# A change to a kernel

A Trainium2 kernel in Tile. Each change is traced through the code before it is run; then its result is given, and at the end why.

## The inputs

From the reference program:

~~~python
kernel_name = 'mk_adj_preln_d2_adj_512_771476'
def setup_inputs(seed: int = 0):
    np.random.seed(seed)
    _w = jnp.asarray
    def _rec_inputs():
        import jax
        import jax.numpy as jnp
        _gk = jax.random.key(seed)
        x = -0.0003929 + 0.9999 * jax.random.normal(jax.random.fold_in(_gk, 1), (64, 256, 512), jnp.float32)
        _a = jax.random.bernoulli(jax.random.fold_in(_gk, 2), 0.015625, (64, 256, 256))
        _a = jnp.logical_or(_a, jnp.eye(256, dtype=bool))
        _af = _a.astype(jnp.float32)
        _af = _af * jax.random.uniform(jax.random.fold_in(_gk, 3), (64, 256, 256), jnp.float32, 0.05, 1)
        adj = _af
        return x, adj
    x, adj = _rec_inputs()
    def _L0_gnn_setup():
        import jax, jax.numpy as jnp
        import numpy as np
        EPS = 1e-06
        key = jax.random.key(seed)
        k1, k2, k3 = jax.random.split(key, 3)
        B, N, F, O = (8, 4096, 512, 512)
        x = jax.random.normal(k1, (B, N, F), dtype=jnp.float32)
        adj = jax.random.uniform(k2, (B, N, N), dtype=jnp.float32)
        W = jax.random.normal(k3, (O, 2 * F), dtype=jnp.float32) * (1.0 / np.sqrt(2 * F))
        return {'x': x, 'adj': adj, 'W': W}
    _L0_gnn_all = _L0_gnn_setup()
    _L0_gnn_in = {k: v for k, v in _L0_gnn_all.items() if k in ('W', )}
    del _L0_gnn_all
    def _L1_gnn_setup():
        import jax, jax.numpy as jnp
        import numpy as np
        B, N, DIN, DOUT, K = (4, 2048, 512, 512, 3)
        key = jax.random.key(seed)
        ks = jax.random.split(key, 8)
        X = jax.random.normal(ks[0], (B, N, DIN), dtype=jnp.float32)
        A = jax.random.uniform(ks[1], (B, N, N), dtype=jnp.float32)
        Wv = jax.random.normal(ks[2], (DIN, DOUT), dtype=jnp.float32) * 0.02
        bv = jax.random.normal(ks[3], (DOUT,), dtype=jnp.float32) * 0.02
        aw = jax.random.normal(ks[4], (2 * DOUT, 1), dtype=jnp.float32) * 0.05
        ab = jax.random.normal(ks[5], (1,), dtype=jnp.float32) * 0.05
        Wk = jax.random.normal(ks[6], (K, DIN, DOUT), dtype=jnp.float32) * 0.02
        bk = jax.random.normal(ks[7], (K, DOUT), dtype=jnp.float32) * 0.02
        return {'X': X, 'A': A, 'Wv': Wv, 'bv': bv, 'aw': aw, 'ab': ab, 'Wk': Wk, 'bk': bk}
    _L1_gnn_all = _L1_gnn_setup()
    _L1_gnn_in = {k: v for k, v in _L1_gnn_all.items() if k in ('Wv', 'bv', 'aw', 'ab', 'Wk', 'bk', )}
    del _L1_gnn_all
    return {
        "x": x,
        "adj": adj,
        "L0_gnn_W": _L0_gnn_in["W"],
        "L1_gnn_Wv": _L1_gnn_in["Wv"],
        "L1_gnn_bv": _L1_gnn_in["bv"],
        "L1_gnn_aw": _L1_gnn_in["aw"],
        "L1_gnn_ab": _L1_gnn_in["ab"],
        "L1_gnn_Wk": _L1_gnn_in["Wk"],
        "L1_gnn_bk": _L1_gnn_in["bk"],
    }
~~~

## The kernel

This version passes the check below.

~~~python
from contextlib import ExitStack
import concourse.bass as bass
import concourse.tile as tile
from concourse import mybir
from concourse.masks import make_identity
from concourse._compat import with_exitstack
FP = mybir.dt.float32
BF = mybir.dt.bfloat16
AF = mybir.ActivationFunctionType
ALU = mybir.AluOpType
AX = mybir.AxisListType
P = 128
Q = 32
LN_EPS = 1e-5
DEG_EPS = 1e-6
SUM_EPS = 1e-12
SLOPE = 0.2
def bcast(ap, offset, n):
    return bass.AP(tensor=ap.tensor, offset=ap.offset + offset, ap=[[0, P], [1, n]])
@with_exitstack
def gnn_two_layers(ctx: ExitStack, tc: tile.TileContext, x, adj, w0, wv, bv, aw, ab, wk, bk, out):
    nc = tc.nc
    G, N, F = x.shape
    NC, FC, NW = N // P, F // P, wk.shape[0]
    assert N == NC * P and F == FC * P == 512 and NC == 2 and NW == 3
    half = F // 2
    HW = half + 2
    const = ctx.enter_context(tc.tile_pool(name="const", bufs=1))
    loads = ctx.enter_context(tc.tile_pool(name="loads", bufs=3))
    early = ctx.enter_context(tc.tile_pool(name="early", bufs=2))
    small = ctx.enter_context(tc.tile_pool(name="small", bufs=4))
    dram = ctx.enter_context(tc.tile_pool(name="dram", bufs=2, space=bass.MemoryType.DRAM))
    X, A = {}, {}
    def load(g, what):
        if what is X:
            X[g] = loads.tile([P, NC, F], FP, name="x")
            nc.sync.dma_start(X[g], x[g].rearrange("(c p) f -> p c f", p=P))
        else:
            A[g] = loads.tile([P, NC, N], FP, name="a", bufs=4)
            nc.sync.dma_start(A[g], adj[g].rearrange("(c p) j -> p c j", p=P))
    names = ("b11", "b21", "b22", "t1", "t2", "t3", "t4")
    def forms(name, width):
        return {k: const.tile([P, FC // 2, width], FP, name=f"{name}_{k}") for k in names}
    B0, B1, B2 = forms("l0", F), forms("l1", F), forms("l1s", HW)
    bk_sb = const.tile([P, F], FP, name="bk_sb")
    c0 = const.tile([P, 1], FP, name="c0")
    ident = const.tile([P, P], FP, name="ident")
    mhalf = const.tile([P, NC], FP, name="mhalf")
    zero = const.tile([P, F], BF, name="zero")
    def combine(b, b12):
        nc.vector.tensor_sub(b["t1"], b12, b["b11"])
        yield
        nc.vector.tensor_sub(b["t2"], b["b22"], b["t1"])
        yield
        nc.vector.tensor_sub(b["t3"], b["b22"], b12)
        yield
        nc.vector.tensor_sub(b["t4"], b["b21"], b["t2"])
        yield
    def weights_l0(w0_sb, sp, spp):
        b12 = sp.tile([P, FC // 2, F], FP, name="l0_b12")
        for oc in range(FC):
            for side in range(2):
                pt = spp.tile([P, FC, P], FP, name="tr")
                for k in range(FC):
                    kc = side * FC + k
                    nc.tensor.transpose(pt[:, k, :], w0_sb[oc][:, kc * P : (kc + 1) * P], ident)
                put = nc.scalar.copy if side else nc.vector.tensor_copy
                for kh, to in enumerate((b12, B0["b22"]) if side else (B0["b11"], B0["b21"])):
                    put(to[:, :, oc * P : (oc + 1) * P], pt[:, 2 * kh : 2 * kh + 2, :])
        for _ in combine(B0, b12):
            pass
    def flipped_on_pe(src, width, pool, spp, name):
        t = pool.tile([P, width // P, P, NC], FP, name=name, bufs=1)
        for c in range(NC):
            pt = spp.tile([P, FC, P], FP, name="tr")
            for k in range(width // P):
                nc.tensor.transpose(pt[:, k, :], src[:, c, k * P : (k + 1) * P], ident)
            (nc.scalar.copy if c else nc.vector.tensor_copy)(t[:, :, :, c], pt[:, : width // P, :])
        return t
    def weights_l1():
        aw_sb, *wv_sb, b12 = (work.tile([P, 2, F], FP, name=n, bufs=3 if n == "x1" else 1) for n in ("x1", "u", "o", "q1"))
        b12s = work.tile([P, NC, 2, HW], FP, name="e", bufs=2).rearrange("p c s w -> p (c s) w")[:, : FC // 2, :]
        scr, bv_sb = (work.tile([P, F], FP, name=n) for n in ("z0", "z1"))
        biases = [work.tile([P, F], FP, name=n) for n in ("m16_1", "m167_1", "tt")]
        vc = small.tile([P, 2, FC], FP, name="vc", bufs=1)
        cc = small.tile([P, 2], FP, name="cc", bufs=1)
        ab_sb = small.tile([P, 1], FP, name="ab_sb", bufs=1)
        src = [wk[k].rearrange("(h c p) o -> h p c o", p=P, h=2) for k in range(NW)]
        nc.sync.dma_start(aw_sb.rearrange("p s f -> p (s f)"), bcast(aw, 0, 2 * F))
        for h in range(2):
            nc.sync.dma_start(wv_sb[h], wv.rearrange("(h c p) o -> h p c o", p=P, h=2)[h])
        yield
        halves = ((b12s, 0, 1), (B2["b22"], 1, 1), (B2["b11"], 0, 0), (B2["b21"], 1, 0))
        for to, kh, col in halves:
            nc.sync.dma_start(to[:, :, :half], src[0][kh][:, :, col * half : (col + 1) * half])
            nc.gpsimd.memset(to[:, :, half + 1], 0.0)
        yield
        for to, k, kh in ((b12, 2, 0), (B1["b22"], 2, 1), (B1["b11"], 1, 0), (B1["b21"], 1, 1)):
            nc.sync.dma_start(to, src[k][kh])
        yield
        for c in range(FC):
            for s in range(2):
                nc.vector.scalar_tensor_tensor(scr, wv_sb[c // 2][:, c % 2, :], 1.0, aw_sb[:, s, :], op0=ALU.mult,
                                               op1=ALU.mult, accum_out=vc[:, s, c : c + 1])
            yield
        for to, kh, col in halves:
            nc.vector.tensor_copy(to[:, :, half], vc[:, col, 2 * kh : 2 * kh + 2])
        yield
        yield from combine(B2, b12s)
        nc.sync.dma_start(bv_sb, bcast(bv, 0, F))
        nc.sync.dma_start(ab_sb, bcast(ab, 0, 1))
        for k in range(NW):
            nc.sync.dma_start(biases[k], bcast(bk, k * F, F))
        yield
        for s in range(2):
            nc.vector.scalar_tensor_tensor(scr, bv_sb, 1.0, aw_sb[:, s, :], op0=ALU.mult, op1=ALU.mult,
                                           accum_out=cc[:, s : s + 1])
        nc.vector.scalar_tensor_tensor(c0, cc[:, 0:1], cc[:, 1:2], ab_sb, op0=ALU.add, op1=ALU.add)
        yield
        yield from combine(B1, b12)
        nc.vector.tensor_add(bk_sb, biases[0], biases[1])
        nc.vector.tensor_add(bk_sb, bk_sb, biases[2])
        yield
    def norm_relu(src, to):
        stats = small.tile([P, NC, 6], FP, name="stats")
        mv = small.tile([P, NC, 2], FP, name="mv")
        for c in range(NC):
            nc.vector.bn_stats(stats[:, c, :], src[:, c, :])
            nc.vector.bn_aggr(mv[:, c, :], stats[:, c, :])
            if c == 0:
                yield
        ve = small.tile([P, NC], FP, name="ve")
        nc.gpsimd.tensor_scalar(ve, mv[:, :, 1], LN_EPS, None, op0=ALU.add)
        rstd = small.tile([P, NC], FP, name="rstd")
        nc.gpsimd.tensor_tensor(rstd, ve, mhalf, op=ALU.pow)
        yield
        nmr = small.tile([P, NC], FP, name="nmr")
        nc.vector.scalar_tensor_tensor(nmr, mv[:, :, 0], -1.0, rstd, op0=ALU.mult, op1=ALU.mult)
        for c in range(NC):
            nc.scalar.activation(to[:, c, :], src[:, c, :], AF.Relu, bias=nmr[:, c : c + 1],
                                 scale=rstd[:, c : c + 1])
            yield
    class Flip:
        def __init__(self, width, name):
            self.width, self.name = width, name
            self.turned = early.tile([P, width // Q, Q, NC], FP, name=f"turned{width}", bufs=2 if width == N else 1)
            self.d = dram.tile([width, P // Q, Q * NC], FP, name="d" + name)
        def turn(self, src, c=slice(None)):
            nc.vector.transpose(self.turned.rearrange("p b r c -> p c b r")[:, c],
                                src.rearrange("p c (b s) -> p c b s", s=Q)[:, c])
        def put(self):
            for q in range(P // Q):
                nc.sync.dma_start(self.d[:, q, :].rearrange("(b s) m -> s b m", s=Q),
                                  self.turned[q * Q : (q + 1) * Q].rearrange("p b r c -> p b (r c)"))
        def get(self, pool, bufs=1):
            t = pool.tile([P, self.width // P, P, NC], FP, name=self.name, bufs=bufs)
            nc.sync.dma_start(t.rearrange("p k n c -> p k (n c)"),
                              self.d.rearrange("(k p) q m -> p k (q m)", p=P))
            return t
    def blocks(ht, pool, name, bufs=1):
        a11, a12, a21, a22 = (ht[:, 2 * k : 2 * k + 2, :, c] for c in range(2) for k in range(2))
        s1, s2, s3, s4 = (pool.tile([P, 2, P], FP, name=f"{name}_s{i}", bufs=bufs) for i in range(1, 5))
        nc.gpsimd.tensor_add(s1, a21, a22)
        nc.gpsimd.tensor_sub(s2, s1, a11)
        nc.gpsimd.tensor_sub(s3, a11, a21)
        nc.gpsimd.tensor_sub(s4, a12, s2)
        return a11, a12, a22, s1, s2, s3, s4
    def matmul(ps, lhs, rhs, start, stop):
        nc.tensor.matmul(ps, lhs, rhs, start=start, stop=stop, skip_group_check=True)
    def seven(a, b, banks, width, name, c12, c22, c11=None, c21=None):
        a11, a12, a22, s1, s2, s3, s4 = a
        p, r, d = (bank[:, :width] for bank in banks)
        def add(ps, lhs, rhs, start=False):
            for k in range(FC // 2):
                matmul(ps, lhs[:, k, :], rhs[:, k, :], start and k == 0, k == FC // 2 - 1)
        add(p, a11, b["b11"], True)
        nc.scalar.copy(r, p)
        yield
        add(p, s2, b["t2"])
        nc.scalar.copy(d, p)
        m16 = work.tile([P, width], FP, name=f"m16_{name}")
        nc.scalar.copy(m16, p)
        yield
        add(r, a12, b["b21"])
        if c11 is not None:
            nc.scalar.copy(c11, r)
        yield
        add(d, s3, b["t3"])
        m167 = work.tile([P, width], FP, name=f"m167_{name}")
        nc.scalar.copy(m167, d)
        yield
        add(p, s1, b["t1"], True)
        nc.vector.tensor_add(c22, p, m167)
        yield
        add(d, a22, b["t4"])
        if c21 is not None:
            nc.scalar.copy(c21, d)
        yield
        add(p, s4, b["b22"])
        nc.vector.tensor_add(c12, p, m16)
        yield
    def spread(accs, lt, rhs):
        for k in reversed(range(NC)):
            for c in range(NC):
                matmul(accs[c], lt[:, k, :, c], rhs[:, k, :], False, k == 0)
            yield
    H0T, ANT, X1, H1T, E, TT, Q1, SJI = ({} for _ in range(8))
    def scaled(a):
        deg = small.tile([P, NC], FP, name="deg")
        nc.vector.tensor_reduce(deg, a, AX.X, ALU.add)
        rdeg = small.tile([P, NC], FP, name="rdeg")
        nc.vector.tensor_scalar_max(deg, deg, DEG_EPS)
        nc.vector.reciprocal(rdeg, deg)
        an = early.tile([P, NC, N], FP, name="an", bufs=2)
        for c in range(NC):
            nc.scalar.mul(an[:, c, :], a[:, c, :], rdeg[:, c : c + 1])
        return an
    def prepare(g):
        h = early.tile([P, NC, F], FP, name="h", bufs=1)
        yield from norm_relu(X[g], h)
        flip = Flip(F, "h0t")
        flip.turn(h, 0)
        yield
        flip.turn(h, 1)
        flip.put()
        yield
        an = scaled(A[g])
        yield
        flip_a = Flip(N, "ant")
        flip_a.turn(an)
        flip_a.put()
        yield
        ht = flip.get(early)
        yield
        H0T[g] = blocks(ht, early, "h0t")
        yield
        ANT[g] = flip_a.get(early)
        yield
    def layer0(g):
        q = work.tile([P, NC, F], FP, name="q0")
        yield from seven(H0T.pop(g), B0, banks0, F, "0", q[:, 0, :], q[:, 1, :])
        steps = spread(banks0[1:], ANT.pop(g), q)
        next(steps)
        yield
        next(steps)
        x, x1 = X.pop(g), work.tile([P, NC, F], FP, name="x1", bufs=3)
        for c in range(NC):
            nc.vector.scalar_tensor_tensor(x1[:, c, :], banks0[1 + c], 0.0, x[:, c, :], op0=ALU.max, op1=ALU.add)
        X1[g] = x1
        yield
    def turn1(g):
        h = early.tile([P, NC, F], FP, name="h", bufs=1)
        yield from norm_relu(X1[g], h)
        flip = Flip(F, "h1t")
        flip.turn(h, 0)
        yield
        flip.turn(h, 1)
        flip.put()
        yield
        ht = flip.get(work, 2)
        yield
        H1T[g] = blocks(ht, work, "h1t", 2)
        yield
    def own(g):
        e = E[g] = work.tile([P, NC, 2, HW], FP, name="e", bufs=2)
        yield from seven(H1T[g], B2, [banks0[0]] + banks2, HW, "s", e[:, 0, 1, :], e[:, 1, 1, :],
                         e[:, 0, 0, :], e[:, 1, 0, :])
        sj = small.tile([P, NC], FP, name="sj")
        nc.vector.tensor_copy(sj, e[:, :, 0, half])
        si = small.tile([P, 2, NC], FP, name="si")
        nc.vector.tensor_scalar(si[:, 0, :], e[:, :, 1, half], c0, None, op0=ALU.add)
        nc.vector.tensor_scalar(si[:, 1, :], si[:, 0, :], SLOPE, None, op0=ALU.mult)
        SJI[g] = sj, si
        yield
    def transition(g):
        sj, si = SJI.pop(g)
        d = dram.tile([P, NC], FP, name="ds")
        nc.sync.dma_start(d, sj)
        yield
        row = work.tile([P, P, NC], FP, name="row")
        nc.sync.dma_start(row.rearrange("p n c -> p (n c)"),
                          d.rearrange("p c -> (p c)").rearrange("(o n) -> o n", o=1).to_broadcast([P, N]))
        yield
        z = [work.tile([P, NC, N], FP, name=f"z{i}") for i in range(2)]
        for i, scale in enumerate((1.0, SLOPE)):
            for c in range(NC):
                nc.scalar.activation(z[i][:, c, :].rearrange("p (c n) -> p c n", c=NC),
                                     row.rearrange("p n c -> p c n"), AF.Exp, bias=si[:, i, c : c + 1], scale=scale)
            yield
        nc.vector.tensor_max(z[0], z[0], z[1])
        yield
        tot = small.tile([P, NC], FP, name="tot")
        for c in range(NC):
            nc.vector.scalar_tensor_tensor(z[1][:, c, :], z[0][:, c, :], 1.0, A[g][:, c, :], op0=ALU.mult,
                                           op1=ALU.mult, accum_out=tot[:, c : c + 1])
        del A[g]
        yield
        rtot = small.tile([P, NC], FP, name="rtot")
        nc.vector.tensor_scalar(tot, tot, SUM_EPS, None, op0=ALU.add)
        nc.vector.reciprocal(rtot, tot)
        t = early.tile([P, NC, N], FP, name="an", bufs=2)
        for c in range(NC):
            nc.scalar.mul(t[:, c, :], z[1][:, c, :], rtot[:, c : c + 1])
        yield
        flip = Flip(N, "tt")
        flip.turn(t)
        flip.put()
        yield
        TT[g] = flip.get(work)
        yield
    def pair(g):
        q = Q1[g] = work.tile([P, NC, F], FP, name="q1")
        yield from seven(H1T.pop(g), B1, banks1, F, "1", q[:, 0, :], q[:, 1, :])
    def twice(g):
        e, tt, x1, q = E.pop(g), TT.pop(g), X1.pop(g), Q1.pop(g)
        def seed(c):
            nc.vector.tensor_add(banks1[c].rearrange("p (s f) -> p s f", s=2), e[:, c, :, :half],
                                 bk_sb.rearrange("p (s f) -> p s f", s=2))
        u = work.tile([P, NC, F], FP, name="u")
        steps = spread(banks1[1:], tt, q)
        seed(0)
        next(steps)
        yield
        next(steps)
        for c in range(NC):
            nc.scalar.copy(u[:, c, :], banks1[1 + c])
        yield
        seed(1)
        yield
        o = work.tile([P, NC, F], FP, name="o")
        for c in range(NC):
            for k in range(NC):
                matmul(banks1[c], tt[:, k, :, c], u[:, k, :], False, k == NC - 1)
            nc.vector.scalar_tensor_tensor(o[:, c, :], banks1[c], 0.0, x1[:, c, :], op0=ALU.max, op1=ALU.add)
            yield
        nc.sync.dma_start(out[g].rearrange("(c p) f -> p c f", p=P), o)
        yield
    def loads_of(g):
        for what in (X, A):
            load(g, what)
            yield
    def first(sp, spp):
        load(0, X)
        w0_sb = [sp.tile([P, 2 * F], FP, name=f"w0_sb{oc}") for oc in range(FC)]
        for oc in range(FC):
            nc.sync.dma_start(w0_sb[oc], w0[oc * P : (oc + 1) * P, :])
        load(0, A)
        for what in (X, A):
            load(1, what)
        make_identity(nc, ident)
        nc.gpsimd.memset(mhalf, -0.5)
        nc.gpsimd.memset(zero, 0.0)
        h = early.tile([P, NC, F], FP, name="h", bufs=1)
        for _ in norm_relu(X[0], h):
            pass
        H0T[0] = blocks(flipped_on_pe(h, F, early, spp, "h0t"), early, "h0t")
        weights_l0(w0_sb, sp, spp)
        ANT[0] = flipped_on_pe(scaled(A[0]), N, early, spp, "ant")
    TURN = ("EWU NL NEU mUIWL NL NNU NEL EWNU EUL ENL ENL EWP WNL L IO MP MO MP WO MP EMO NMP WO WP O WO MOP")
    LAST = "mEU UE UO UO U UO P O EEP O EEP O EEP OOO eP E eP P u ue ueu eu uep ep ep ep ep p p V V V V V V"
    def run(order, pieces):
        for step in order.replace(" ", ""):
            next(pieces.get(step, iter(())), None)
    with tc.manual_schedule(engines={getattr(mybir.EngineType, e) for e in ("PE", "DVE", "Activation", "Pool", "SP")}):
        with tc.tile_pool(name="setup", bufs=1) as sp, \
                tc.tile_pool(name="setup_ps", bufs=3, space=bass.MemoryType.PSUM) as spp:
            first(sp, spp)
        work = ctx.enter_context(tc.tile_pool(name="work", bufs=1))
        psum = ctx.enter_context(tc.tile_pool(name="psum", bufs=1, space=bass.MemoryType.PSUM))
        banks0 = [psum.tile([P, F], FP, name=f"bank0_{i}") for i in range(3)]
        banks1 = [psum.tile([P, F], FP, name=f"bank1_{i}") for i in range(3)]
        banks2 = [psum.tile([P, F], FP, name=f"bank2_{i}") for i in range(2)]
        for bank in banks0[1:] + banks1[1:] + banks2:
            nc.tensor.matmul(bank, zero[:, :P], zero, start=True, stop=True)
        norms, w = {}, weights_l1()
        for g in range(G):
            norms[g] = turn1(g)
            run(TURN, {"I": loads_of(g + 2) if g + 2 < G else iter(()), "N": prepare(g + 1) if g + 1 < G else iter(()),
                       "L": layer0(g), "M": norms[g], "W": w,
                       **({"m": norms.pop(g - 1), "O": own(g - 1)} if g > 0 else {}),
                       **({"E": transition(g - 2), "P": pair(g - 2)} if g > 1 else {}),
                       **({"U": twice(g - 3)} if g > 2 else {})})
        run(LAST, {"m": norms.pop(G - 1), "U": twice(G - 3), "E": transition(G - 2), "P": pair(G - 2),
                   "O": own(G - 1), "u": twice(G - 2), "e": transition(G - 1), "p": pair(G - 1), "V": twice(G - 1)})
_INS = ["x", "adj", "L0_gnn_W", "L1_gnn_Wv", "L1_gnn_bv", "L1_gnn_aw", "L1_gnn_ab", "L1_gnn_Wk", "L1_gnn_bk"]
_OUTS = [((64, 256, 512), "float32")]
def kernel(**inputs):
    import numpy as _np
    import concourse.bacc as _bacc
    import concourse.tile as _tile
    from concourse import mybir as _mybir
    from concourse.bass_utils import run_bass_kernel_spmd as _run
    nc = _bacc.Bacc("TRN2", target_bir_lowering=False, num_devices=1)
    arrays, args = {}, []
    for name in _INS:
        a = _np.ascontiguousarray(inputs[name])
        arrays[f"in_{name}_dram"] = a
        args.append(nc.dram_tensor(f"in_{name}_dram", a.shape, _mybir.dt.from_np(a.dtype), kind="ExternalInput").ap())
    for i, (shape, dtype) in enumerate(_OUTS):
        dt = _mybir.dt.from_np(_np.dtype(dtype))
        args.append(nc.dram_tensor(f"out_{i}_dram", shape, dt, kind="ExternalOutput").ap())
    with _tile.TileContext(nc) as tc:
        gnn_two_layers(tc, *args)
    r = _run(nc, [arrays], core_ids=[0])
    got = tuple(r.results[0][f"out_{i}_dram"] for i in range(len(_OUTS)))
    return got[0]
~~~

## The check

Each version is built for the chip and then run in the instruction-level simulator with its race detector on. The run must end, and the outputs must be finite and agree with the reference within bounds. A version can fail by a data race, a semaphore race, a deadlock, NaN or inf, wrong values, a read of memory that it has not written, or a refusal by the build. The simulator fills memory that was never written with NaN and refuses most reads of bytes that still belong to an earlier tile. Tile gives a tile its slot at its first write; tiles of one tag take their slots in the order in which the code first writes them, while other ready work may be reordered; a deadlock over slots is found when the kernel is built.

## Change 1, to the kernel above

~~~diff
--- before.py
+++ after.py
@@ -1,3 +1,4 @@
+import itertools
 from contextlib import ExitStack
 import concourse.bass as bass
 import concourse.tile as tile
@@ -29,6 +30,11 @@
     loads = ctx.enter_context(tc.tile_pool(name="loads", bufs=3))
     early = ctx.enter_context(tc.tile_pool(name="early", bufs=2))
     small = ctx.enter_context(tc.tile_pool(name="small", bufs=4))
+    work = ctx.enter_context(tc.tile_pool(name="work", bufs=1))
+    psum = ctx.enter_context(tc.tile_pool(name="psum", bufs=1, space=bass.MemoryType.PSUM))
+    banks0 = [psum.tile([P, F], FP, name=f"bank0_{i}") for i in range(3)]
+    banks1 = [psum.tile([P, F], FP, name=f"bank1_{i}") for i in range(3)]
+    banks2 = [psum.tile([P, F], FP, name=f"bank2_{i}") for i in range(2)]
     dram = ctx.enter_context(tc.tile_pool(name="dram", bufs=2, space=bass.MemoryType.DRAM))
     X, A = {}, {}
     def load(g, what):
@@ -47,49 +53,47 @@
     ident = const.tile([P, P], FP, name="ident")
     mhalf = const.tile([P, NC], FP, name="mhalf")
     zero = const.tile([P, F], BF, name="zero")
-    def combine(b, b12):
-        nc.vector.tensor_sub(b["t1"], b12, b["b11"])
-        yield
-        nc.vector.tensor_sub(b["t2"], b["b22"], b["t1"])
-        yield
-        nc.vector.tensor_sub(b["t3"], b["b22"], b12)
-        yield
-        nc.vector.tensor_sub(b["t4"], b["b21"], b["t2"])
-        yield
-    def weights_l0(w0_sb, sp, spp):
-        b12 = sp.tile([P, FC // 2, F], FP, name="l0_b12")
-        for oc in range(FC):
-            for side in range(2):
-                pt = spp.tile([P, FC, P], FP, name="tr")
-                for k in range(FC):
-                    kc = side * FC + k
-                    nc.tensor.transpose(pt[:, k, :], w0_sb[oc][:, kc * P : (kc + 1) * P], ident)
-                put = nc.scalar.copy if side else nc.vector.tensor_copy
-                for kh, to in enumerate((b12, B0["b22"]) if side else (B0["b11"], B0["b21"])):
-                    put(to[:, :, oc * P : (oc + 1) * P], pt[:, 2 * kh : 2 * kh + 2, :])
-        for _ in combine(B0, b12):
-            pass
-    def flipped_on_pe(src, width, pool, spp, name):
-        t = pool.tile([P, width // P, P, NC], FP, name=name, bufs=1)
-        for c in range(NC):
-            pt = spp.tile([P, FC, P], FP, name="tr")
-            for k in range(width // P):
-                nc.tensor.transpose(pt[:, k, :], src[:, c, k * P : (k + 1) * P], ident)
-            (nc.scalar.copy if c else nc.vector.tensor_copy)(t[:, :, :, c], pt[:, : width // P, :])
+    def combine(b, b12, eng=(nc.vector,) * 4):
+        for e, to, x, y in zip(eng, ("t3", "t1", "t2", "t4"), ("b22", None, "b22", "b21"), (None, "b11", "t1", "t2")):
+            e.tensor_sub(b[to], b12 if x is None else b[x], b12 if y is None else b[y])
+            yield
+    def turned_on_pe(blocks, banks):
+        for i in range(0, len(blocks), FC):
+            pt = next(banks).rearrange("p (k n) -> p k n", k=FC)
+            for k, block in enumerate(blocks[i : i + FC]):
+                nc.tensor.transpose(pt[:, k, :], block, ident)
+            yield pt
+    def weights_l0(w0_sb, b12, banks):
+        for side, to in enumerate(((B0["b11"], B0["b21"]), (b12, B0["b22"]))):
+            pts = turned_on_pe([w0_sb[oc][:, (side * FC + k) * P :][:, :P] for oc in range(FC) for k in range(FC)], banks)
+            for oc, pt in enumerate(pts):
+                for kh in range(2):
+                    (nc.scalar.copy if oc % 2 else nc.vector.tensor_copy)(to[kh][:, :, oc * P : (oc + 1) * P],
+                                                                         pt[:, 2 * kh : 2 * kh + 2, :])
+    def flipped_on_pe(src, width, banks, pool, name, bufs=1):
+        t = pool.tile([P, width // P, P, NC], FP, name=name, bufs=bufs)
+        for c in range(NC):
+            for pt in turned_on_pe([src[:, c, k * P : (k + 1) * P] for k in range(width // P)], banks):
+                (nc.scalar.copy if c else nc.vector.tensor_copy)(t[:, :, :, c], pt[:, : width // P, :])
         return t
+    def spare(name, bufs=1):
+        return work.tile([P, 2, F], FP, name=name, bufs=bufs).rearrange("p s f -> p (s f)")
     def weights_l1():
-        aw_sb, *wv_sb, b12 = (work.tile([P, 2, F], FP, name=n, bufs=3 if n == "x1" else 1) for n in ("x1", "u", "o", "q1"))
-        b12s = work.tile([P, NC, 2, HW], FP, name="e", bufs=2).rearrange("p c s w -> p (c s) w")[:, : FC // 2, :]
+        aw_sb = spare("x1", 3).rearrange("p (s f) -> p s f", s=2)
+        wv_sb = [work.tile([P, NC, 2, HW], FP, name="e", bufs=2).rearrange("p c s w -> p (c s w)")[:, : 2 * F]
+                 .rearrange("p (c f) -> p c f", c=2) for _ in range(2)]
+        b12s = spare("u")[:, : FC // 2 * HW].rearrange("p (c w) -> p c w", w=HW)
+        b12 = spare("o").rearrange("p (c f) -> p c f", f=F)
         scr, bv_sb = (work.tile([P, F], FP, name=n) for n in ("z0", "z1"))
-        biases = [work.tile([P, F], FP, name=n) for n in ("m16_1", "m167_1", "tt")]
+        two = work.tile([P, FC, P, NC], FP, name="h1t", bufs=2).rearrange("p k n c -> p (k n c)")
+        biases = [two[:, :F], two[:, F:], work.tile([P, F], FP, name="tt")]
         vc = small.tile([P, 2, FC], FP, name="vc", bufs=1)
         cc = small.tile([P, 2], FP, name="cc", bufs=1)
         ab_sb = small.tile([P, 1], FP, name="ab_sb", bufs=1)
         src = [wk[k].rearrange("(h c p) o -> h p c o", p=P, h=2) for k in range(NW)]
-        nc.sync.dma_start(aw_sb.rearrange("p s f -> p (s f)"), bcast(aw, 0, 2 * F))
+        nc.sync.dma_start(aw_sb, bcast(aw, 0, 2 * F))
         for h in range(2):
             nc.sync.dma_start(wv_sb[h], wv.rearrange("(h c p) o -> h p c o", p=P, h=2)[h])
-        yield
         halves = ((b12s, 0, 1), (B2["b22"], 1, 1), (B2["b11"], 0, 0), (B2["b21"], 1, 0))
         for to, kh, col in halves:
             nc.sync.dma_start(to[:, :, :half], src[0][kh][:, :, col * half : (col + 1) * half])
@@ -97,6 +101,10 @@
         yield
         for to, k, kh in ((b12, 2, 0), (B1["b22"], 2, 1), (B1["b11"], 1, 0), (B1["b21"], 1, 1)):
             nc.sync.dma_start(to, src[k][kh])
+        nc.sync.dma_start(bv_sb, bcast(bv, 0, F))
+        nc.sync.dma_start(ab_sb, bcast(ab, 0, 1))
+        for k in range(NW):
+            nc.sync.dma_start(biases[k], bcast(bk, k * F, F))
         yield
         for c in range(FC):
             for s in range(2):
@@ -105,23 +113,22 @@
             yield
         for to, kh, col in halves:
             nc.vector.tensor_copy(to[:, :, half], vc[:, col, 2 * kh : 2 * kh + 2])
-        yield
         yield from combine(B2, b12s)
-        nc.sync.dma_start(bv_sb, bcast(bv, 0, F))
-        nc.sync.dma_start(ab_sb, bcast(ab, 0, 1))
-        for k in range(NW):
-            nc.sync.dma_start(biases[k], bcast(bk, k * F, F))
-        yield
         for s in range(2):
             nc.vector.scalar_tensor_tensor(scr, bv_sb, 1.0, aw_sb[:, s, :], op0=ALU.mult, op1=ALU.mult,
                                            accum_out=cc[:, s : s + 1])
         nc.vector.scalar_tensor_tensor(c0, cc[:, 0:1], cc[:, 1:2], ab_sb, op0=ALU.add, op1=ALU.add)
-        yield
-        yield from combine(B1, b12)
         nc.vector.tensor_add(bk_sb, biases[0], biases[1])
         nc.vector.tensor_add(bk_sb, bk_sb, biases[2])
         yield
-    def norm_relu(src, to):
+        yield from combine(B1, b12, (nc.gpsimd,) * 4)
+    def finished(steps):
+        while True:
+            try:
+                next(steps)
+            except StopIteration as end:
+                return end.value
+    def norm_relu(src):
         stats = small.tile([P, NC, 6], FP, name="stats")
         mv = small.tile([P, NC, 2], FP, name="mv")
         for c in range(NC):
@@ -136,10 +143,12 @@
         yield
         nmr = small.tile([P, NC], FP, name="nmr")
         nc.vector.scalar_tensor_tensor(nmr, mv[:, :, 0], -1.0, rstd, op0=ALU.mult, op1=ALU.mult)
-        for c in range(NC):
-            nc.scalar.activation(to[:, c, :], src[:, c, :], AF.Relu, bias=nmr[:, c : c + 1],
+        h = early.tile([P, NC, F], FP, name="h", bufs=1)
+        for c in range(NC):
+            nc.scalar.activation(h[:, c, :], src[:, c, :], AF.Relu, bias=nmr[:, c : c + 1],
                                  scale=rstd[:, c : c + 1])
             yield
+        return h
     class Flip:
         def __init__(self, width, name):
             self.width, self.name = width, name
@@ -216,8 +225,7 @@
             nc.scalar.mul(an[:, c, :], a[:, c, :], rdeg[:, c : c + 1])
         return an
     def prepare(g):
-        h = early.tile([P, NC, F], FP, name="h", bufs=1)
-        yield from norm_relu(X[g], h)
+        h = yield from norm_relu(X[g])
         flip = Flip(F, "h0t")
         flip.turn(h, 0)
         yield
@@ -236,21 +244,21 @@
         yield
         ANT[g] = flip_a.get(early)
         yield
-    def layer0(g):
-        q = work.tile([P, NC, F], FP, name="q0")
-        yield from seven(H0T.pop(g), B0, banks0, F, "0", q[:, 0, :], q[:, 1, :])
-        steps = spread(banks0[1:], ANT.pop(g), q)
+    def layer0(g, banks=None, name="0"):
+        banks = banks or banks0
+        q = work.tile([P, NC, F], FP, name=f"q{name}")
+        yield from seven(H0T.pop(g), B0, banks, F, name, q[:, 0, :], q[:, 1, :])
+        steps = spread(banks[1:], ANT.pop(g), q)
         next(steps)
         yield
         next(steps)
         x, x1 = X.pop(g), work.tile([P, NC, F], FP, name="x1", bufs=3)
         for c in range(NC):
-            nc.vector.scalar_tensor_tensor(x1[:, c, :], banks0[1 + c], 0.0, x[:, c, :], op0=ALU.max, op1=ALU.add)
+            nc.vector.scalar_tensor_tensor(x1[:, c, :], banks[1 + c], 0.0, x[:, c, :], op0=ALU.max, op1=ALU.add)
         X1[g] = x1
         yield
     def turn1(g):
-        h = early.tile([P, NC, F], FP, name="h", bufs=1)
-        yield from norm_relu(X1[g], h)
+        h = yield from norm_relu(X1[g])
         flip = Flip(F, "h1t")
         flip.turn(h, 0)
         yield
@@ -261,9 +269,9 @@
         yield
         H1T[g] = blocks(ht, work, "h1t", 2)
         yield
-    def own(g):
+    def own(g, p=None):
         e = E[g] = work.tile([P, NC, 2, HW], FP, name="e", bufs=2)
-        yield from seven(H1T[g], B2, [banks0[0]] + banks2, HW, "s", e[:, 0, 1, :], e[:, 1, 1, :],
+        yield from seven(H1T[g], B2, [p or banks0[0]] + banks2, HW, "s", e[:, 0, 1, :], e[:, 1, 1, :],
                          e[:, 0, 0, :], e[:, 1, 0, :])
         sj = small.tile([P, NC], FP, name="sj")
         nc.vector.tensor_copy(sj, e[:, :, 0, half])
@@ -339,48 +347,65 @@
         for what in (X, A):
             load(g, what)
             yield
-    def first(sp, spp):
+    def set_bits(banks):
+        for bank in banks:
+            nc.tensor.matmul(bank, zero[:, :P], zero, start=True, stop=True)
+    def first(tr_banks):
         load(0, X)
-        w0_sb = [sp.tile([P, 2 * F], FP, name=f"w0_sb{oc}") for oc in range(FC)]
+        w0_sb = [spare(*n) for n in (("x1", 3), ("q1",), ("u",), ("o",))]
         for oc in range(FC):
             nc.sync.dma_start(w0_sb[oc], w0[oc * P : (oc + 1) * P, :])
-        load(0, A)
-        for what in (X, A):
-            load(1, what)
+        for g, what in ((1, X), (0, A), (1, A)):
+            load(g, what)
         make_identity(nc, ident)
         nc.gpsimd.memset(mhalf, -0.5)
         nc.gpsimd.memset(zero, 0.0)
-        h = early.tile([P, NC, F], FP, name="h", bufs=1)
-        for _ in norm_relu(X[0], h):
-            pass
-        H0T[0] = blocks(flipped_on_pe(h, F, early, spp, "h0t"), early, "h0t")
-        weights_l0(w0_sb, sp, spp)
-        ANT[0] = flipped_on_pe(scaled(A[0]), N, early, spp, "ant")
-    TURN = ("EWU NL NEU mUIWL NL NNU NEL EWNU EUL ENL ENL EWP WNL L IO MP MO MP WO MP EMO NMP WO WP O WO MOP")
+        set_bits(banks0[1:] + banks1[1:])
+        h = finished(norm_relu(X[0]))
+        H0T[0] = blocks(flipped_on_pe(h, F, tr_banks, early, "h0t"), early, "h0t")
+        b12 = spare("q0").rearrange("p (c f) -> p c f", f=F)
+        weights_l0(w0_sb, b12, tr_banks)
+        sums = combine(B0, b12, (nc.gpsimd,) + (nc.vector,) * 3)
+        for _ in range(3):
+            next(sums)
+        yield
+        next(sums)
+        yield
+        ANT[0] = flipped_on_pe(scaled(A[0]), N, tr_banks, early, "ant")
+        yield
+    def second(tr_banks):
+        h = yield from norm_relu(X[1])
+        t = flipped_on_pe(h, F, tr_banks, work, "h1t", 2)
+        yield
+        H0T[1] = blocks(t, work, "h1t", 2)
+        yield
+        ANT[1] = flipped_on_pe(scaled(A[1]), N, tr_banks, early, "ant")
+        set_bits(banks2)
+        yield
+    TURN = "EU NL NEU mUIL NL NNU NEL ENU EUL ENL ENL EP NL L IO MP MO MP O MP EMO NMP O P O O MOP"
+    FIRST = (
+        "F IIWWA SSA FA SSA FSSA QB QA B QA QQB A QQA WB aWB aQSB QaWQB aaWWB WWB "
+        "aQIC bWWC bIRWC bWaC RbaWC bWC bRC "
+        "IbOC ROPC ROP cROP cbROP RcOP RcOOE cP RcRP "
+        "EDo cDo NEEDo EENDo cEDo NEDo NDoo eNEDk INeDk EdeNUk deNUk eUkU kdU dkNeUkp NeNp edkIp Nep dIp dp p "
+    )
     LAST = "mEU UE UO UO U UO P O EEP O EEP O EEP OOO eP E eP P u ue ueu eu uep ep ep ep ep p p V V V V V V"
     def run(order, pieces):
         for step in order.replace(" ", ""):
             next(pieces.get(step, iter(())), None)
     with tc.manual_schedule(engines={getattr(mybir.EngineType, e) for e in ("PE", "DVE", "Activation", "Pool", "SP")}):
-        with tc.tile_pool(name="setup", bufs=1) as sp, \
-                tc.tile_pool(name="setup_ps", bufs=3, space=bass.MemoryType.PSUM) as spp:
-            first(sp, spp)
-        work = ctx.enter_context(tc.tile_pool(name="work", bufs=1))
-        psum = ctx.enter_context(tc.tile_pool(name="psum", bufs=1, space=bass.MemoryType.PSUM))
-        banks0 = [psum.tile([P, F], FP, name=f"bank0_{i}") for i in range(3)]
-        banks1 = [psum.tile([P, F], FP, name=f"bank1_{i}") for i in range(3)]
-        banks2 = [psum.tile([P, F], FP, name=f"bank2_{i}") for i in range(2)]
-        for bank in banks0[1:] + banks1[1:] + banks2:
-            nc.tensor.matmul(bank, zero[:, :P], zero, start=True, stop=True)
-        norms, w = {}, weights_l1()
-        for g in range(G):
-            norms[g] = turn1(g)
+        norms = {g: turn1(g) for g in range(G)}
+        tr_banks = itertools.cycle([banks1[0], *banks2])
+        run(FIRST, {"F": first(tr_banks), "S": second(itertools.cycle(banks2)), "W": weights_l1(),
+                    "I": itertools.chain(*map(loads_of, range(2, 6))), "A": layer0(0), "B": layer0(1, banks1, "1"),
+                    "C": layer0(2), "D": layer0(3), "Q": prepare(2), "R": prepare(3), "N": prepare(4),
+                    "a": norms[0], "b": norms[1], "c": norms[2], "d": norms[3], "O": own(0), "o": own(1, banks1[0]),
+                    "k": own(2), "P": pair(0), "p": pair(1), "E": transition(0), "e": transition(1), "U": twice(0)})
+        for g in range(4, G):
             run(TURN, {"I": loads_of(g + 2) if g + 2 < G else iter(()), "N": prepare(g + 1) if g + 1 < G else iter(()),
-                       "L": layer0(g), "M": norms[g], "W": w,
-                       **({"m": norms.pop(g - 1), "O": own(g - 1)} if g > 0 else {}),
-                       **({"E": transition(g - 2), "P": pair(g - 2)} if g > 1 else {}),
-                       **({"U": twice(g - 3)} if g > 2 else {})})
-        run(LAST, {"m": norms.pop(G - 1), "U": twice(G - 3), "E": transition(G - 2), "P": pair(G - 2),
+                       "L": layer0(g), "M": norms[g], "m": norms[g - 1], "O": own(g - 1), "E": transition(g - 2),
+                       "P": pair(g - 2), "U": twice(g - 3)})
+        run(LAST, {"m": norms[G - 1], "U": twice(G - 3), "E": transition(G - 2), "P": pair(G - 2),
                    "O": own(G - 1), "u": twice(G - 2), "e": transition(G - 1), "p": pair(G - 1), "V": twice(G - 1)})
 _INS = ["x", "adj", "L0_gnn_W", "L1_gnn_Wv", "L1_gnn_bv", "L1_gnn_aw", "L1_gnn_ab", "L1_gnn_Wk", "L1_gnn_bk"]
 _OUTS = [((64, 256, 512), "float32")]
~~~

### Trace

1. The diff, hunk by hunk.
 - `work`, `psum` and all eight banks are created at the top; the pools `setup` and `setup_ps` disappear.
 - `combine` is reordered to t3, t1, t2, t4, with an engine per step.
 - `turned_on_pe`, `weights_l0` and `flipped_on_pe` transpose into working banks.
 - `weights_l1` stages through tags x1, e (two tiles), u, o, z0, z1, h1t, tt, and its DMAs move earlier.
 - `norm_relu` makes its own `h` (tag h, 1 slot) just before the activations.
 - `layer0` takes banks and a name; `own` takes a bank `p`.
 - `set_bits`, `first` and `second` are new; w0 is staged in x1, q1, u, o and b12 in q0.
 - `FIRST` interleaves graphs 0 to 4; `TURN` starts at g = 4.

2. `combine`. The zip gives t3 = b22 - b12, t1 = b12 - b11, t2 = b22 - t1, t4 = b21 - t2. These are the former formulas, and each operand exists before use. The Pool variant touches only SBUF tiles, so the no-PSUM rule holds. The first three steps run in F1 and finish b12; t4 comes at F2, before A6 reads it. Closed.

3. Space. PSUM holds 3 + 3 + 2 = 8 one-bank tiles, and nothing else asks for PSUM. No new SBUF tag appears: `layer0(1, banks1, "1")` uses q1, m16_1 and m167_1, which existed. The staging shapes fit: b12s needs 2 * 258 = 516 of 1024 floats, each wv half 1024 of 1032, and `two` is 4 * 128 * 2 = 1024, which makes two biases of 512. Closed.

4. Numbering of `FIRST` by its space-separated groups:
 - 1 F, 2 IIWWA, 3 SSA, 4 FA, 5 SSA, 6 FSSA, 7 QB, through 13 QQA, 19 WWB, 20 aQIC, 28 ROPC.
 - 36 EDo, 37 cDo, 38 NEEDo, 39 EENDo, 40 cEDo, 41 NEDo, 42 NDoo, 43 eNEDk, 44 INeDk, 45 EdeNUk, 46 deNUk, 47 eUkU, 48 kdU, 49 dkNeUkp.
 All five engines are listed in `manual_schedule`, so each queue follows the written order. A tile is safe only if the last reader of the slot's former holder is issued earlier or does not depend on the new write.

5. Tags x and a. X3 is loaded at group 20, and X0 is last read by A9 at 13. X4 loads at 27, after B9 at 19. A4 loads at 44, and A0's last reader is E6 at 39. A5 loads at 53, after e6 at 49. Each reader comes first, so these close.

6. Tag ant (1 slot): ANT[0] is written at F3 (6) and read at A8 and A9 (12, 13); ANT[1] is written at S7 (16) and read at B8 and B9 (18, 19). Tag h in `second`: S3 and S4 write it at group 5 and S5 turns it at 6. Weight staging: W11 is the last reader of aw_sb, at group 21. Closed.

7. Tag x1, 3 slots. Do four live tiles ever meet? `layer0` makes seven yields in `seven`, one after the first `spread` step, and in its ninth entry writes `x1`. Tiles in order: w0 (F1), aw (W1), X1[0] (A9, group 13), X1[1] (B9, group 19, in w0's slot), X1[2] (C9, group 28, in aw's slot after W11), X1[3] (D9).
 The D letters fall in groups 36, 37, 38, 39, 40, 41, 42, 43, 44, so D9 is in group 44: `nc.vector.scalar_tensor_tensor(x1[:, c, :], banks[1 + c], 0.0, x[:, c, :], ...)`.

8. Is X1[0] dead by then? `twice(0)` still reads it: `nc.vector.scalar_tensor_tensor(o[:, c, :], banks1[c], 0.0, x1[:, c, :], ...)`. Its first five entries are U1 seed and spread, U2 spread and u, U3 seed(1), U4 o for c = 0, U5 o for c = 1. The first five U letters are at 45, 46, 47, 47, 48, so X1[0] is read last at 48.
 X1[1] and X1[2] belong to `twice(1)` and `twice(2)`, which run still later. All three slots are live at 44.

9. The wait is therefore circular. The DVE instruction of D9 waits for X1[0]'s release, and that release needs DVE instructions of U4 and U5, which stand behind it on the same queue. The Trainium skill gives VectorE a strict FIFO, so it cannot reach them. The old steady turn avoided this: in `TURN` U5 is in `ENU`, while the ninth L comes only in the lone `L` group.

10. Tag e, 2 slots, tested the same way. The two wv tiles end at W6. E[0] is own(0), E[1] is own(1) (o), E[2] is own(2) (k). The k letters begin at 43, 44, 45, and the third entry of `seven` does `nc.scalar.copy(c11, r)`, the first write of E[2], in group 45. E[0] is read by `seed(1)` at U3, group 47, and E[1] is live too.
 That `seed(1)` writes banks1[1] after U2's `nc.scalar.copy(u[:, c, :], banks1[1 + c])`, which stands behind the blocked ACT copy. This is a second, independent cycle.

11. PSUM bits. `set_bits(banks2)` restores both banks after the transposes, before own(0). banks1[0] is different: own(1) uses it as `p` and `add(p, a11, b["b11"], True)` covers 258 columns. By the Trainium skill's PSUM page the first matmul of a group clears the bits of the whole 2 KiB bank, so columns 258 to 511 are left clear.
 Pair(0) had set them all, but P ends at 35 and o runs 36 to 42. `twice(0)` then seeds banks1[0] and accumulates with start False at U4, before pair(1) starts at 49. Columns 258 to 511 of graph 0's first 128 rows would lose their seed. That is a wrong-value fault, met only if the run gets so far.

12. Tag tt: biases end at W11, TT[0] is written at E9 (43) and read to U5 (48), TT[1] is written at e9 (52). That order closes.

13. Ranking. The x1 cycle at D9 and the e cycle at k3 hold on every schedule with the written queue order, and a slot deadlock is found at build time. The bit loss in banks1[0] needs execution. The forecast is a deadlock at the build, first at the fourth live x1 tile.

Verdict before the run: it deadlocks (chance of passing: 4 in 100).

### Result

The version deadlocked.

~~~text
DeadlockException: Deadlock detected!
Tile x1_818 (needed by I-819, InstTensorScalarPtr from kernel.py::257) is waiting for a slot of tag 'x1' (without tag= or offset=, a tile's tag is its name) of pool 'work' (bufs=3); all of that tag's slots are held by x1_378, x1_464, x1_580.
If the tiles on a line above must be live at the same time, raise bufs= for their tag or give some of them another tag.
  line 427, in kernel: with _tile.TileContext(nc) as tc:
~~~

## Trying a fix

Steps 7 to 9 found the named fault: x1_818 is X1[3] at D9, and x1_378, x1_464 and x1_580 are X1[0] to X1[2]. Steps 10 and 11 found two more, tag e at k3 and the cleared bits of banks1[0]; all three need mending.

~~~diff
--- before.py
+++ after.py
@@ -274,4 +274,6 @@
         yield from seven(H1T[g], B2, [p or banks0[0]] + banks2, HW, "s", e[:, 0, 1, :], e[:, 1, 1, :],
                          e[:, 0, 0, :], e[:, 1, 0, :])
+        if p is not None:
+            set_bits([p])
         sj = small.tile([P, NC], FP, name="sj")
         nc.vector.tensor_copy(sj, e[:, :, 0, half])
@@ -388,5 +390,5 @@
         "aQIC bWWC bIRWC bWaC RbaWC bWC bRC "
         "IbOC ROPC ROP cROP cbROP RcOP RcOOE cP RcRP "
-        "EDo cDo NEEDo EENDo cEDo NEDo NDoo eNEDk INeDk EdeNUk deNUk eUkU kdU dkNeUkp NeNp edkIp Nep dIp dp p "
+        "EDo cDo NEEDo EENDo cEDo NEDo NDoo eNEDk INeUUUUUDk EdeNk deNk ek kd dkNeUkp NeNp edkIp Nep dIp dp p "
     )
     LAST = "mEU UE UO UO U UO P O EEP O EEP O EEP OOO eP E eP P u ue ueu eu uep ep ep ep ep p p V V V V V V"
~~~

U1 to U5 now precede D9 in group 44 and k3 in group 45, so X1[0] and E[0] have had their last readers issued before either slot is asked for. E9 and P7 come earlier still, and no tile is added. The matmul at o8 sets all 512 columns of banks1[0] before U1 seeds it. The remaining risk is another fault behind the deadlock; a recount of the tags h, h1t, ant, q1, tt and a finds none. Chance of passing: 88 in 100.

The patched version passed the check.

The run confirms that the patched version builds and passes; it was not run on a chip. The patch cures the slot fault: U1 to U5, of which U4 and U5 read X1[0], now stand before D9, and U3 before k3. It gives up part of the interleaving, since the first five entries of `twice(0)` are issued as one block in `INeUUUUUDk`. The message also offers more `bufs`; whether SBUF has the room was not counted. Neither the `e` reorder nor `set_bits([p])` was tested alone.

## Why change 1 failed

A first write waits until a slot of its tag is released. `manual_schedule` lists DVE, so a release that needs a later DVE instruction never comes: here the write of X1[3] at D9 waits for U4 and U5, which stand behind it. The check's slot rule and the code decide this. Before the change `x1` also had three slots, but in `TURN` the fifth U stood in `EWNU`, ahead of the ninth L in the lone `L` group.

On a chip. The build stops while the instructions are being ordered, so no program exists and nothing reaches a chip.

The trace in hindsight. The forecast was right. Steps 7 to 9 decided it; the recounted groups hold.

Step 9 has one false quote: "The old steady turn avoided this: in `TURN` U5 is in `ENU`". The old string has `EWNU`; `ENU` is the new one. Step 1 calls `first` new, but the kernel before the change already had it as `first(sp, spp)`; it was rewritten.

Step 10's `e` cycle follows from the code, but no run shows it. The patched version lacks it, because `EdeNk` holds the third k and the third U stands one group earlier.

Step 11's loss of the bits of banks1[0] follows from the Trainium skill's PSUM page, but no printed run shows it either. The patched version sets the whole bank's bits again at the end of `own(1, banks1[0])`, before `twice(0)` seeds it.

To carry over. When a hand-written issue order is rearranged, count for each tag the tiles still to be read at the moment of each first write, and compare with `bufs`, above all where the writer and the releasing reader share one in-order engine. A full tag is a deadlock only where the release itself waits, for example through queue order or data, for that first write; otherwise the write merely waits.
